# A change to a kernel

A Trainium2 kernel in raw Bass. Each change is traced through the code before it is run; then its result is given, and at the end why.

## The inputs

From the reference program:

~~~python
kernel_name = 'mk_adj_preln_d2_adj_r2_26a72e'
_drawn_inputs = setup_inputs
def setup_inputs(seed: int=0):
    np.random.seed(seed)
    _w = jnp.asarray
    def _rec_inputs():
        import jax
        import jax.numpy as jnp
        _gk = jax.random.key(seed)
        x = -0.000929 + 1 * jax.random.normal(jax.random.fold_in(_gk, 1), (8192, 128), jnp.float32)
        _a = jax.random.bernoulli(jax.random.fold_in(_gk, 2), 0.00195312, (8192, 8192))
        _a = jnp.logical_or(_a, jnp.swapaxes(_a, -1, -2))
        _a = jnp.logical_or(_a, jnp.eye(8192, dtype=bool))
        adj = _a.astype(jnp.int32)
        return (x, adj)
    x, adj = _rec_inputs()
    def _L0_gnn_setup():
        import jax, jax.numpy as jnp
        import numpy as np
        N = 4096
        IN = 128
        OUT = 128
        THR = 0.0001
        ALPHA = 0.2
        NEG = -1000000000.0
        key = jax.random.key(seed)
        k1, k2, k3, k4 = jax.random.split(key, 4)
        inp = jax.random.normal(k1, (N, IN), jnp.float32)
        W = jax.random.normal(k2, (IN, OUT), jnp.float32) * (1.414 * np.sqrt(2.0 / (IN + OUT)))
        a = jax.random.normal(k3, (2 * OUT, 1), jnp.float32) * (1.414 * np.sqrt(2.0 / (2 * OUT + 1)))
        adj = jax.random.randint(k4, (N, N), 0, 2, jnp.int32)
        return {'input': inp, 'W': W, 'a': a, 'adj': adj, 'M': N}
    _L0_gnn_all = _L0_gnn_setup()
    _L0_gnn_in = {k: v for k, v in _L0_gnn_all.items() if k in ('W', 'a')}
    del _L0_gnn_all
    def _L1_gnn_setup():
        import jax, jax.numpy as jnp
        import numpy as np
        ALPHA = 0.2
        NEG_INF = -9000000000000000.0
        key = jax.random.key(seed)
        k1, k2, k3, k4 = jax.random.split(key, 4)
        N, F_IN, F_OUT = (4096, 128, 128)
        h = jax.random.normal(k1, (N, F_IN), dtype=jnp.float32)
        adj = jax.random.randint(k2, (N, N), 0, 2, dtype=jnp.int32)
        W = jax.random.normal(k3, (F_IN, F_OUT), dtype=jnp.float32) * (1.414 / np.sqrt(F_IN))
        a = jax.random.normal(k4, (2 * F_OUT, 1), dtype=jnp.float32) * (1.414 / np.sqrt(2 * F_OUT))
        return {'h': h, 'adj': adj, 'W': W, 'a': a}
    _L1_gnn_all = _L1_gnn_setup()
    _L1_gnn_in = {k: v for k, v in _L1_gnn_all.items() if k in ('W', 'a')}
    del _L1_gnn_all
    return {'x': x, 'adj': adj, 'L0_gnn_W': _L0_gnn_in['W'], 'L0_gnn_a': _L0_gnn_in['a'], 'L1_gnn_W': _L1_gnn_in['W'], 'L1_gnn_a': _L1_gnn_in['a']}
def setup_inputs(seed=0):
    import zlib
    import numpy as np
    out = dict(_drawn_inputs(seed))
    spreads = {}
    factors = {'L1_gnn_a': 8.0}
    for name, (base, spread) in spreads.items():
        noise = np.random.default_rng([zlib.crc32(name.encode()), seed]).standard_normal(out[name].shape)
        drawn = base * np.exp(spread * noise) if base else spread * noise
        out[name] = jnp.asarray(drawn.astype(out[name].dtype))
    for name, factor in factors.items():
        out[name] = (out[name] * factor).astype(out[name].dtype)
    return out
~~~

## The kernel

This version passes the check below. Parts that the changes do not touch are left out, as marked.

~~~python
import math
from contextlib import ExitStack
import concourse.bass as bass
from concourse import mybir
ALU = mybir.AluOpType
ACT = mybir.ActivationFunctionType
AX = mybir.AxisListType
F32 = mybir.dt.float32
BF16 = mybir.dt.bfloat16
U8 = mybir.dt.uint8
U16 = mybir.dt.uint16
I32 = mybir.dt.int32
N = 8192
F = 128
# ... lines 15 to 17 left out
HZ = F + 3
# ... lines 19 to 24 left out
BP = P // 4
# ... lines 26 to 33 left out
XP = 8
XQ = 4
UN = 6
LEAD = 4
LOOPS = (T - LEAD) // UN
G = 8
GW = G * P
NG = T // G
BK = 4
HALVES = 2
COLS = 2
LC = N // BK // COLS
CT = T // COLS
SBT = 8
SUBS = CT // SBT
NSUB = T // SBT
PIECES = HALVES * BK * BK
ORDER = [3, 0, 1, 2, 4, 5, 6, 7]
KEPT = COLS * ORDER[0]
PASSES = list(range(NG * COLS)) + [KEPT + 1] + [COLS * g + c for g in ORDER[1:] for c in range(COLS)]
# ... lines 54 to 60 stand in the diff
HALF = 0.5
FAST_SPREAD = 85.0
REACH = 20.0
SHIFT = 30.0
MARGIN = 0.01
R_LIMIT = math.exp((1.0 - ALPHA) * REACH)
SMALL = 1e-30
NEVER = 1e30
def kernel_program(nc, x, adj, W0, a0, W1, a1, out):
    ctx = ExitStack()
    def sb(name, shape, dt=F32):
        return ctx.enter_context(nc.sbuf_tensor(name, shape, dt))
    def ps(name, cols):
        return ctx.enter_context(nc.psum_tensor(name, [P, cols], F32))
    sems = {}
    def sem(name):
        if name not in sems:
            sems[name] = ctx.enter_context(nc.semaphore(name))
        return sems[name]
    with ctx:
# ... lines 81 to 91 left out
        piece_rows = sb("piece_rows", [P, T * BK * COLS], I32)
        ident = sb("ident", [P, P])
        ones = sb("ones", [P, P])
        one_each = sb("one_each", [P, BP])
# ... lines 96 to 106 left out
        z_sums = sb("z_sums", [P, XP])
# ... lines 108 to 110 left out
        rows_of = sb("rows_of", [P, BK, P])
        cnt = [sb(f"cnt{i}", [P, BK, G, COLS]) for i in range(2)]
        quarter_counts = sb("quarter_counts", [P, BK, G])
        inv = sb("inv", [P, G])
        fl = sb("fl", [P, G])
# ... lines 116 to 146 left out
        psum = ps("psum", 8 * 512)
        def bank(i, banks=1):
# ... lines 149 to 156 left out
        d_mid = nc.dram_tensor("d_mid", [1, N], F32, kind="Internal").ap()
        edgesT = nc.dram_tensor("edgesT", [SUBS, P, SBT * GW], U8, kind="Internal").ap()
        packs = [part(h * CT * P, CT * P) for h in range(HALVES)]
        pack_bytes = [w.bitcast(U8).rearrange("p (a w k) -> p k a w", a=BK, k=BK) for w in packs]
        pack_words = [w.rearrange("p (a m j) -> p m a j", a=BK, j=BP) for w in packs]
        edges = part(2 * N, ER * SBT * GW // 4)
        edge_words = edges.rearrange("p (s b h i) -> p s h b i", s=ER, b=SBT, h=HALVES)
        edge_bytes = edges.bitcast(U8).rearrange("p (s b n k) -> p s b k n", s=ER, b=SBT, k=BK)
        edge_blocks = edges.bitcast(U8).rearrange("p (s w) -> p s w", s=ER)
        adj_in = [part(4 * N - (NA - i) * LC, LC).bitcast(I32) for i in range(NA)]
        assert 2 * N + ER * SBT * GW // 4 <= 4 * N - NA * LC
        adj_in_loaded = [sem(f"adj_in_loaded{i}") for i in range(NA)]
        masked = sem("masked")
        turned = sem("edges_turned")
        edges_stored = sem("edges_stored")
        adj_pieces = adj.rearrange("r (w n) -> (r w) n", n=LC)
        p = "p_"
# ... lines 174 to 180 stand in the diff
        Wa_done = sem(p + "Wa_done")
        W_ext_ready = sem(p + "W_ext_ready")
        var_ready = [sem(p + f"var_ready{i}") for i in range(2)]
        std_ready = [sem(p + f"std_ready{i}") for i in range(2)]
        z_ready = [sem(p + f"z_ready{i}") for i in range(2)]
        z_turned = [sem(p + f"z_turned{i}") for i in range(2)]
        zT_ready = [sem(p + f"zT_ready{i}") for i in range(2)]
        h_done = [sem(p + f"h_done{i}") for i in range(2)]
        h_kept = [sem(p + f"h_kept{i}") for i in range(2)]
        sd_kept = sem(p + "sd_kept")
        h1_stored = sem(p + "h1_stored")
        h1_loaded = sem(p + "h1_loaded")
        extremes_ready = sem(p + "extremes_ready")
        extremes_turned = sem(p + "extremes_turned")
        extreme_ready = sem(p + "extreme_ready")
        extreme_spread = sem(p + "extreme_spread")
        r_ready = sem(p + "r_ready")
# ... lines 198 to 234 left out
        x_all = part(N, N).rearrange("p (t f) -> p t f", f=F)
# ... lines 236 to 239 left out
        at += 4 * GW
        assert at <= 5 * N
        zTs = [yy, ye]
        r_diag = hr
        xo = hr
        sds = [sd_col, sd_next]
        ref = base
        D_next, rho_next, r_next = [sd_col[:].rearrange("p t k -> p (t k)")[:, i * T:(i + 1) * T] for i in range(3)]
        D_inv = invalid
        no_edges = lin
        mean_cols = hr[:, 0:P]
        TP = T // XP
        def tiles(ap):
            return ap.rearrange("p (t f) -> p t f", t=G)
        def eight_of(ap, i):
            return ap.rearrange("(g p t) f -> g p t f", g=NG, p=P)[i]
        def quarters(ap, i):
# ... lines 257 to 266 stand in the diff
            return bank(2 * (i % 2) if layer == 0 else 4 * (i % 2), 2)
        def h_ps(i, half):
# ... lines 269 to 278 stand in the diff
        spread_ps = bank(7)
        first_spread_ps = bank(7)[:, 2 * HZ:512]
        first_rT_ps = bank(6)[:, 2 * HZ:512]
        risk_ps = bank(6)
        spare_ps = bank(0)
        mean_ps = bank(7)
        def acc_tile(g, k):
            b = bank(g % 2 * (G // 2) + k // 2)
            return b[:, k % 2 * 256:k % 2 * 256 + FZ]
        def sums_of(g):
            four = bank(g % 2 * (G // 2), G // 2).rearrange("p (k c) -> p k c", c=256)
            return four[:, :, F]
        def counts_at(g):
            return bank(g % 2 * (G // 2))[:, 160:160 + G]
        def r_of(layer, g):
            row = g if layer == 0 else ORDER[g]
            return r_row[:, row * GW:(row + 1) * GW].rearrange("p (k n) -> p k n", k=BK)
        def piece(n):
            g, c = divmod(PASSES[n // PIECES], COLS)
            r = n % PIECES
            h, k, a = r // (BK * BK), r // BK % BK, r % BK
            return g, c, h, k, a
        def load_piece(pool, n):
# ... lines 302 to 304 left out
            column = ((g * G + 2 * k + h) * BK + a) * COLS + c
# ... lines 306 to 308 left out
        def mask_piece(act, n):
            g, c, h, k, a = piece(n)
            act.wait_ge(adj_in_loaded[n % NA], 16 * (n // NA + 1))
            if n >= PIECES and k == 0 and a == 0:
                act.wait_ge(turned, turn_number(n // PIECES - 1, h, SUBS - 1))
            into = cnt[g % 2][:, a, 2 * k + h, c:c + 1] if n < NG * COLS * PIECES else None
# ... lines 315 to 318 left out
        def place(turn, s):
            return (turn if turn < NG * COLS else turn + 1) * SUBS + s
        def slot(place):
            return place % ER
        def turn_edges(dve, turn, h, s):
            at = place(turn, s)
            if s == 0:
                dve.wait_ge(masked, turn * PIECES + (h + 1) * BK * BK)
# ... lines 327 to 330 left out
                .then_inc(turned, 1)
        def pool_fast(pool):
            steps = [0]
            def step(ins):
                steps[0] += 1
                ins.then_inc(index_made, 1)
                pool.wait_ge(index_made, steps[0])
            def indices(c, t0, t1):
                for b in range(BK):
                    q = slice(b * BP, (b + 1) * BP)
                    tt = slice((c * CT + t0) * BK * COLS, (c * CT + t1) * BK * COLS)
                    step(nc.gpsimd.iota(piece_rows[q, tt].rearrange("p (t a c) -> p t a c", a=BK, c=COLS),
                                        pattern=[[BP * (N // LC), t1 - t0], [N // LC * LC, BK], [BK, COLS]],
                                        base=b + (c * CT * P + t0 * BP) * (N // LC), channel_multiplier=N // LC))
            nc.gpsimd.memset(ident[:], 0.0).then_inc(ident_made, 1)
            pool.wait_ge(ident_made, 1)
            nc.gpsimd.affine_select(out=ident[:], in_=ident[:], compare_op=ALU.not_equal, fill=1.0,
# ... lines 348 to 363 stand in the diff
        def store_last(eng, half, which):
            eng.wait_ge(half_ready, half + 1)
            mine = slice(half * TP // 2, (half + 1) * TP // 2)
            for q, block in quarters(out, ORDER[NG - 1])[2 * which:2 * which + 2]:
                eng.dma_start(block[:, mine, :], tiles(xo)[q, mine]).then_inc(out_stored, 16)
        def sync_fast(sp):
            def load_weights(layer, W_in, a_in):
                sp.dma_start(W_exts[layer][:, 0:F], W_in).then_inc(w_loaded[layer], 16)
                sp.dma_start(a_threes[layer][:, 0:1], a_in[0:F, :]).then_inc(w_loaded[layer], 16)
                sp.dma_start(a_threes[layer][:, 1:2], a_in[F:2 * F, :]).then_inc(w_loaded[layer], 16)
            def store_kept(s):
                sp.wait_ge(turned, turn_number(KEPT, HALVES - 1, s))
                sp.dma_start(edgesT[s], edge_blocks[:, slot(place(KEPT, s))]).then_inc(edges_stored, 16)
            def load_kept(s):
                at = NG * NSUB + s
                sp.wait_ge(formed, (at - ER + 1) * SBT)
                sp.dma_start(edge_blocks[:, slot(at)], edgesT[s]).then_inc(edges_loaded, 16)
# ... lines 381 to 383 left out
            def load_xr(g):
                if g >= 1:
                    sp.wait_ge(z_turned[1], g)
                for q, block in quarters(x, g):
                    sp.dma_start(tiles(xr)[q], block).then_inc(xr_loaded, 16)
            def store_h1(i):
                sp.wait_ge(h_kept[1], 2 * (i + 1))
                sp.dma_start(h1_mid[i], ye).then_inc(h1_stored, 16)
            def load_h1(i):
                if i == 0:
                    sp.wait_ge(h1_stored, 16 * READY)
                sp.wait_ge(summed, (NG - 1) * T + (i + 1) * TP)
                sp.dma_start(h_all[:, part_of(1, i), 0:F], h1_mid[i].rearrange("p (t f) -> p t f", f=F))\
                    .then_inc(first_loaded if i == 0 else h1_loaded, 16)
            def store_r(no, t0, t1):
                sp.wait_ge(rows_ready, no + 1)
                sp.dma_start(r_mid.rearrange("o (t p) -> (o t) p", p=P)[t0:t1], r_rows[0:t1 - t0, :]).then_inc(r_stored, 16)
                sp.wait_ge(r_stored, 16 * (no + 1))
# ... lines 402 to 410 stand in the diff
            store_r(1, G, T)
            load_r(0, slice(GW, 3 * GW))
            load_xr(0)
            sp.wait_ge(formed, T // 2)
            load_r(1, slice(3 * GW, N))
            for g in range(1, NG - 1):
                store_x(g - 1)
                load_xr(g)
                store_h1(g - 1)
                if g == KEPT // COLS - 1:
                    for s in range(SUBS):
                        store_kept(s)
            load_h1(0)
            load_h1(1)
            store_r(2, 0, READY * TP)
            load_r(2, slice(0, READY * GW))
# ... lines 427 to 437 left out
            def store_out(g):
                sp.wait_ge(acc_read, NG + g + 1)
                for q, block in quarters(out, ORDER[g]):
                    sp.dma_start(block, tiles(xo)[q]).then_inc(out_stored, 16)
# ... lines 442 to 450 left out
            for g in range(NG):
                load_residual(g)
                if g >= 1:
                    store_out(g - 1)
            flagged = read_path(sp)
            for half in range(2):
                store_last(sp, half, 0)
            sp.wait_ge(out_stored, 16 * BK * (NG + 1))
            return flagged
        def scalar_fast(act):
            def deviation(layer, no, c):
                act.wait_ge(var_ready[layer], no + 1)
                nc.scalar.activation(std[:, c], var[:, c], ACT.Sqrt).then_inc(std_ready[layer], 1)
            def warm_up(i, function):
                nc.scalar.activation(warm[:, i:i + 1], ones[:, 0:1], function)
            def keep_first_zT(i):
# ... lines 467 to 475 stand in the diff
                    .then_inc(zT_ready[1], 1)
            def next_exps(t0, t1):
                d, c = sd_next[:, t0:t1, 1], slice(t0, t1)
                nc.scalar.activation(rho_next[:, c], d, ACT.Exp, scale=1.0 - ALPHA, bias=exp_bias[:, 1:2])
                nc.scalar.activation(r_next[:, c], sd_next[:, t0:t1, 0], ACT.Exp, scale=ALPHA - 1.0, bias=exp_bias[:, 1:2])\
                    .then_inc(next_ready, 1)
            def keep_sd(i, half):
                act.wait_ge(h_done[1], 2 * i + half + 1)
                ps = h_ps(i, half)
                nc.scalar.activation(sd_next[:, half_of(i, half), :], ps[:, :, F:F + 3], ACT.Identity)\
                    .then_inc(sd_kept, 1)
                if i >= 1:
                    nc.scalar.activation(D_next[:, half_of(i, half)], ps[:, :, F + 1], ACT.Exp, scale=ALPHA,
                                         bias=exp_bias[:, 0:1]).then_inc(D_next_ready, 1)
            def keep_first_h():
                act.wait_ge(x_stored, 16)
# ... lines 492 to 495 left out
            def keep_h(i):
                if i == 1:
                    act.wait_ge(ref_ready, 2)
                    act.wait_ge(sd_kept, 2)
                    nc.scalar.activation(D_next[:, part_of(1, 0)], sd_next[:, part_of(1, 0), 1], ACT.Exp, scale=ALPHA,
                                         bias=exp_bias[:, 0:1])
                if i < READY:
                    act.wait_ge(x_stored, 16 * (i + 1))
                for half in range(2):
                    keep_sd(i, half)
                    if i == READY:
                        act.wait_ge(summed, (NG - 1) * T + (READY + 1) * TP)
                    act.wait_ge(D_next_ready, 2 * i + half - 1)
                    for t in range(half * TP // 2, (half + 1) * TP // 2):
                        b = i * TP + t
                        into = tiles(ye)[:, t, :] if i < READY else h_all[:, b, 0:F]
                        last = nc.scalar.activation(into, h_ps(i, half)[:, t - half * TP // 2, 0:F], ACT.Identity,
                                                    scale=D_next[:, b:b + 1])
                    last.then_inc(h_kept[1], 1)
                act.wait_ge(sd_kept, 2 * (i + 1))
                next_exps(0 if i == 1 else i * TP, (i + 1) * TP)
# ... lines 517 to 519 left out
            def elu(g):
# ... lines 521 to 525 left out
                nc.scalar.activation(ye, yy, ACT.Relu, scale=-1.0).then_inc(y_neg_ready, 1)
                act.wait_ge(y_neg_ready, g + 1)
                nc.scalar.activation(ye, ye, ACT.Exp, scale=-1.0).then_inc(y_exp_ready, 1)
            def make_hr(g):
# ... lines 530 to 532 left out
                for t in range(G):
                    b = g * G + t
                    last = nc.scalar.activation(tiles(hr)[:, t, :], h_all[:, b, 0:F], ACT.Identity,
                                                scale=D_inv[:, b:b + 1])
                last.then_inc(hr_ready, 1)
            def first_r(t0, t1):
                nc.scalar.activation(r_col[:, t0:t1], sd_col[:, t0:t1, 0], ACT.Exp, scale=ALPHA - 1.0,
                                     bias=exp_bias[:, 1:2]).then_inc(r_ready, 1)
            def exps():
                d = sd_col[:, :, 1]
                act.wait_ge(first_sd_kept, 2)
                nc.scalar.activation(D_col[:], d, ACT.Exp, scale=ALPHA, bias=exp_bias[:, 0:1])
                nc.scalar.activation(rho_col[:], d, ACT.Exp, scale=1.0 - ALPHA, bias=exp_bias[:, 1:2])\
                    .then_inc(exps_ready, 1)
                first_r(G, T)
            def low_exps():
                act.wait_ge(low_known, 1)
                nc.scalar.activation(D_inv[:], sd_col[:, :, 1], ACT.Exp, scale=-ALPHA, bias=exp_bias[:, 2:3])
# ... lines 551 to 564 stand in the diff
                    keep_first_zT(zT_at[i])
# ... lines 566 to 572 stand in the diff
                for i in range(PIECES):
                    if s == COLS and i == 0:
                        low_exps()
                    if s % COLS == 0 and i == 8:
                        make_hr(s // COLS - 1)
                    if s % COLS == 0 and s >= 4 and i == 18:
                        deviation(1, s // COLS - 2, part_of(1, s // COLS - 2))
                    if s % COLS == 0 and s >= 4 and i == 29:
                        keep_zT(s // COLS - 2)
                    mask_piece(act, s * PIECES + i)
                    if s % COLS == 0 and s >= 4 and i == PIECES - 1:
                        if s == 4:
                            keep_first_h()
                        else:
                            keep_h(s // COLS - 2)
                    if s % COLS == 1 and s >= 3 and i == BK * BK:
                        elu((s - 3) // COLS)
# ... lines 590 to 592 left out
            deviation(1, NG - 1, part_of(1, NG - 1))
            for n in range((NG * COLS + 1) * PIECES, len(PASSES) * PIECES):
                if n == (NG * COLS + 1) * PIECES + 6:
                    keep_zT(NG - 1)
                if n == (NG * COLS + 1) * PIECES + 9:
                    keep_h(NG - 1)
# ... lines 599 to 604 left out
        def tensor_fast(pe):
            def join_counts(g):
                pe.wait_ge(quartered, g + 1)
                for a in range(BK):
                    last = nc.tensor.matmul(counts_at(g), rows_of[:, a, :], quarter_counts[:, a, :],
                                            start=False, stop=(a == BK - 1), skip_group_check=True)
# ... lines 611 to 621 left out
            def turn_z(layer, i):
                z = x_all[:, part_of(0, i), :] if layer == 0 else tiles(xr)
                pe.wait_ge(z_ready[layer], i + 1)
                if layer == 0 and i >= 2:
                    pe.wait_ge(zT_ready[0], i - 1)
                for t in range(TP):
                    last = nc.tensor.transpose(zT_ps(layer, i)[:, t * P:(t + 1) * P], z[:, t, :], ident[:])
                last.then_inc(z_turned[layer], 1)
            def products(layer, i):
                zT = zTs[i % 2] if layer == 0 else yy
                pe.wait_ge(zT_ready[layer], i + 1)
                for half in range(2):
                    if layer == 0 and i >= 1:
                        pe.wait_ge(h_kept[0], 2 * i - 1 + half)
                    for t in range(TP // 2):
# ... lines 637 to 641 left out
                        last = nc.tensor.matmul(into, zT[:, b * P:(b + 1) * P], W_exts[layer][:, 0:HZ],
                                                start=True, stop=True)
                    last.then_inc(h_done[layer], 1)
            def turn_extremes(no, into):
                pe.wait_ge(extremes_ready, no + 1)
                nc.tensor.transpose(into[0:3, 0:P], extremes, ident[:]).then_inc(extremes_turned, 1)
# ... lines 648 to 654 left out
            def sum_tiles(layer, g):
                for j in range(T):
# ... lines 657 to 670 left out
                    for k in range(G):
# ... lines 672 to 674 left out
                    if layer == 0:
                        if j == 44:
                            join_counts(g)
                        if g == 0 and j == 4:
                            turn_r(1, r_col, rT_ps, G, T)
                        if g == 0 and j == 12:
                            turn_extremes(1, spread_ps)
                        if g == 0 and j == 18:
                            spread_extremes(1, spread_ps)
                        if g == 2 and j == 16:
                            turn_extremes(2, spread_ps)
# ... lines 686 to 689 left out
                        if g >= 1 and j == 49:
                            turn_z(1, g - 1)
                        if g >= 1 and j == 53:
                            products(1, g - 1)
                    elif g == 0:
                        if j == 26:
                            turn_z(1, NG - 1)
                        if j == 30:
                            products(1, NG - 1)
                        if j == 41:
                            pe.wait_ge(h_kept[1], 2 * NG)
                            pe.wait_ge(mean_ready, 1)
                            nc.tensor.matmul(mean_ps[:, 0:F], mean_cols, W_exts[1][:, 0:F], start=True, stop=True)\
                                .then_inc(mean_done, 1)
                            pe.wait_ge(risk_ready, 1)
                            nc.tensor.matmul(risk_ps[:, 0:1], ones[:], flag[:, 0:1], start=True, stop=True)\
                                .then_inc(risk_spread, 1)
                        if j == 49:
                            turn_extremes(3, spread_ps)
                            turn_r(3, r_next, rT_ps[:, P:2 * P], READY * TP, T)
                        if j == 54:
                            spread_extremes(3, spread_ps)
            pe.wait_ge(ident_made, 2)
# ... lines 713 to 727 stand in the diff
                    turn_r(0, r_col, first_rT_ps, 0, G)
                    pe.wait_ge(rows_ready, 1)
                products(0, i)
            for g in range(NG):
                sum_tiles(0, g)
            for g in range(NG):
                sum_tiles(1, g)
            return read_path(pe)
        def vector_fast(dve):
            def link(ins):
                links[0] += 1
                ins.then_inc(chain, 1)
                dve.wait_ge(chain, links[0])
            def keep_WT(layer):
                dve.wait_ge(W_turned, layer + 1)
                nc.vector.tensor_copy(WT, bank(6)[:, 0:P]).then_inc(WT_ready, 1)
                dve.wait_ge(Wa_done, layer + 1)
                nc.vector.tensor_copy(W_exts[layer][:, F:F + 3], bank(7)[:, 0:3]).then_inc(W_ext_ready, 1)
# ... lines 746 to 755 left out
                link(nc.vector.scalar_tensor_tensor(var[:, c], tmp[:, c], F / 4.0, var[:, c], ALU.mult, ALU.add))
                nc.vector.tensor_scalar(var[:, c], var[:, c], 1.0 / F, EPS, ALU.mult, ALU.add)\
                    .then_inc(var_ready[layer], 1)
            def inverse(layer, no, c):
                dve.wait_ge(std_ready[layer], no + 1)
                link(nc.vector.reciprocal(rstd[:, c], std[:, c]))
                link(nc.vector.tensor_tensor(tmp[:, c], rstd[:, c], rstd[:, c], ALU.mult))
                link(nc.vector.tensor_tensor(tmp[:, c], tmp[:, c], var[:, c], ALU.mult))
                link(nc.vector.tensor_scalar(tmp[:, c], tmp[:, c], -0.5, 1.5, ALU.mult, ALU.add))
                link(nc.vector.tensor_tensor(rstd[:, c], rstd[:, c], tmp[:, c], ALU.mult))
            def normalise(layer, i, source, into, t0=0, t1=TP):
                for t in range(t0, t1):
                    b = i * TP + t
                    last = nc.vector.tensor_scalar(into[:, t, :], source[:, t, :], mean[:, b:b + 1],
                                                   rstd[:, b:b + 1], ALU.subtract, ALU.mult)
                if t1 == TP:
                    last.then_inc(z_ready[layer], 1)
# ... lines 773 to 787 stand in the diff
                    nc.vector.tensor_copy(h_all[:, half_of(i, half), :].rearrange("p (a t) c -> p a (t c)", a=2),
                                          first_h_ps(half)).then_inc(h_kept[0], 1)
            def keep_sd(t0, t1):
                return nc.vector.tensor_copy(sd_col[:, t0:t1, :], h_all[:, t0:t1, F:F + 3])
            def reduce_extremes(no, turned):
                dve.wait_ge(extremes_turned, no + 1)
                link(nc.vector.tensor_reduce(extreme[0:3, :], turned[0:3, 0:P], AX.X, ALU.max))
                nc.vector.tensor_scalar(extreme_diag[0:3, :], ident[0:3, 0:3], extreme[0:3, 0:1], None, ALU.mult)\
                    .then_inc(extreme_ready, 1)
            def keep_extremes(no):
                dve.wait_ge(extreme_spread, no + 1)
                nc.vector.tensor_copy(top[:], spread_ps[:, P:P + 1])
                nc.vector.tensor_copy(flag[:, 1:2], spread_ps[:, P + 2:P + 3])
                return nc.vector.tensor_scalar(low[:], spread_ps[:, P + 1:P + 2], -1.0, None, ALU.mult)
            def shifts(of):
                nc.vector.tensor_scalar(exp_bias[:, 0:1], of[:], -ALPHA, SHIFT, ALU.mult, ALU.add)
                return nc.vector.tensor_scalar(exp_bias[:, 1:2], of[:], ALPHA - 1.0, None, ALU.mult)
# ... lines 805 to 812 left out
            def find_reference(layer, step):
                spread = (first_spread_ps, spread_ps)[layer]
                if step == 0:
                    if layer == 0:
                        dve.wait_ge(h_kept[0], 2)
                        link(keep_sd(0, G))
                    else:
                        dve.wait_ge(sd_kept, 2)
                    nc.vector.tensor_reduce(extremes[:, 0:1], sds[layer][:, part_of(1, 0), 1], AX.X, ALU.max)\
                        .then_inc(extremes_ready, 1)
                elif step == 1:
                    reduce_extremes(2 * layer, spread)
                else:
                    dve.wait_ge(extreme_spread, 2 * layer + 1)
                    link(nc.vector.tensor_copy(ref[:], spread[:, P:P + 1]))
                    if layer == 0:
                        nc.vector.tensor_scalar(exp_bias[:, 2:3], ref[:], ALPHA, -SHIFT, ALU.mult, ALU.add)
                    else:
                        dve.wait_ge(low_ready, 1)
                    shifts(ref).then_inc(ref_ready, 1)
# ... lines 833 to 864 left out
            def scales(g):
                mine = slice(g * G, (g + 1) * G)
# ... lines 867 to 881 left out
            def finish_0(g, step):
                if step == 0:
                    scales(g)
                elif step == 1:
                    for k in range(G // 2):
                        scaled(g, k)
                elif step == 2:
                    for k in range(G // 2, G):
                        last = scaled(g, k)
                    last.then_inc(acc_read, 1)
                elif step == 3:
                    dve.wait_ge(y_exp_ready, g + 1)
                    link(nc.vector.scalar_tensor_tensor(ye, ye, -1.0, yy, ALU.add, ALU.max))
                elif step == 4:
                    dve.wait_ge(xr_loaded, 16 * BK * (g + 1))
                    nc.vector.tensor_tensor(ye, ye, xr, ALU.add).then_inc(out_ready, 1)
                elif step == 5:
                    dve.wait_ge(out_ready, g + 1)
                    link(statistics(tiles(ye), g))
                    variance(1, part_of(1, g))
                elif step == 6:
                    inverse(1, g, part_of(1, g))
                elif step == 7:
# ... lines 905 to 907 left out
            def add_means(g):
                dve.wait_ge(res_loaded, (g + 1) * 16)
                for k in range(G):
                    cols = slice(k * F, (k + 1) * F)
                    b = ORDER[g] * G + k
# ... lines 913 to 915 left out
            def finish_1(g):
# ... lines 917 to 919 left out
                if g >= 1:
                    dve.wait_ge(out_stored, g * 16 * BK)
                for k in range(G):
# ... lines 923 to 925 left out
                    if g == NG - 1 and k % (G // 2) == G // 2 - 1:
# ... lines 927 to 929 left out
            def form_tiles(layer, g, between):
                for j in range(T):
                    m = (layer * NG + g) * T + j
                    if m % SBT == 0:
                        if m // CT == NG * COLS:
                            dve.wait_ge(edges_loaded, 16 * SUBS)
                        else:
                            turn = m // CT if layer == 0 else m // CT - 1
# ... lines 938 to 940 left out
                    nc.vector.scalar_tensor_tensor(wTs[m % RING].rearrange("p (k n) -> p k n", k=BK), r_of(layer, g),
# ... lines 942 to 947 left out
            def turn_next(layer, g, j):
                chunk = (layer * NG + g) * COLS + j // CT + 1
                turn = chunk if layer == 0 else chunk - 1
                if j % CT in turn_at and chunk != NG * COLS and turn < len(PASSES):
                    h, s = turn_at[j % CT]
# ... lines 953 to 957 left out
            turn_late = {1: (1, 1), 3: (1, 2), 5: (1, 3)}
            finish_at = {5: 0, 7: 1, 9: 2, 34: 3, 36: 4, 37: 5, 44: 6, 45: 7, 46: 8}
            last_at = {5: 0, 7: 1, 9: 2, 12: 3, 13: 4, 14: 5, 20: 6, 21: 7, 22: 8}
            reference_at = {12: 0, 19: 1, 26: 2}
            nc.vector.memset(half_step[:], -HALF)
            nc.vector.memset(a_threes[0][:, 2:3], 1.0)
            nc.vector.memset(a_threes[1][:, 2:3], 1.0)
            nc.vector.memset(ones[:], 1.0).then_inc(set_up, 1)
            nc.vector.memset(extremes, 0.0)
            link(nc.vector.memset(rows_of[:], 0.0))
            dve.wait_ge(ident_made, 2)
            link(nc.vector.tensor_reduce(one_each[:], ident[:].rearrange("p (b i) -> p i b", b=BK), AX.X, ALU.add))
            for a in range(BK):
                nc.vector.tensor_copy(rows_of[:, a, a * BP:(a + 1) * BP], one_each[:])
            keep_WT(0)
            for i in range(XP // 2):
# ... lines 974 to 994 stand in the diff
            keep_h(2)
            limit_r(r_col, r_ready, 1, 0, G)
            dve.wait_ge(zT_ready[0], 4)
            keep_zT(4)
            keep_rows(0, first_rT_ps, G)
            normalise(0, 6, x_part(6), x_part(6))
            keep_h(3)
            keep_zT(5)
            normalise(0, 7, x_part(7), x_part(7))
            keep_h(4)
            keep_zT(6)
            turn_edges(dve, 0, 0, 0)
            turn_edges(dve, 0, 0, 1)
            keep_h(5)
            keep_zT(7)
            turn_edges(dve, 0, 0, 2)
            turn_edges(dve, 0, 0, 3)
            keep_h(6)
            keep_h(7)
            dve.wait_ge(h_kept[0], 2 * XP)
            keep_sd(G, T).then_inc(first_sd_kept, 2)
# ... lines 1016 to 1019 left out
            for g in range(NG):
                if g in (1, 3):
                    dve.wait_ge(r_loaded[g // 2], 16)
                def between(j):
                    fold_next(g, j)
                    if g == 0 and j == 1:
                        limit_r(r_col, r_ready, 2, G, T)
                    if g == 0 and j == 8:
                        keep_rows(1, rT_ps, T - G)
# ... lines 1029 to 1040 left out
                    if g == 2 and j in reference_at:
                        find_reference(1, reference_at[j])
# ... lines 1043 to 1054 left out
            for g in range(NG):
                if g == READY:
                    dve.wait_ge(r_loaded[3], 16)
                def between(j):
                    if g == 0 and j in last_at:
                        finish_0(NG - 1, last_at[j])
                    if g == 0 and j == 36:
                        nc.vector.tensor_reduce(flag[:, 0:1], at_risk[:], AX.X, ALU.max).then_inc(risk_ready, 1)
                        dve.wait_ge(zT_ready[1], NG)
# ... lines 1064 to 1091 left out
        def general_prepare(layer, x_in, W_in, a_in):
            first = layer == 0
            x_all = weights[0].rearrange("p (t f) -> p t f", f=F)
# ... lines 1095 to 1123 left out
            def wait(eng, sm, per_layer, value):
                eng.wait_ge(sm, layer * per_layer + value)
            x_loaded = [sem(n + f"x_loaded{i}") for i in range(XQ)]
# ... lines 1127 to 1151 left out
            def sync_rows(sp):
# ... lines 1153 to 1155 left out
                for i in range(XQ):
                    c = slice(i * TQ, (i + 1) * TQ)
                    sp.dma_start(x_all[:, c, :], x_view[:, c, :]).then_inc(x_loaded[i], 16)
# ... lines 1159 to 1168 left out
            def vector_rows(dve):
# ... lines 1170 to 1174 left out
                def variance(i):
                    wait(dve, x_loaded[i], 16, 16)
                    c = slice(i * TQ, (i + 1) * TQ)
                    for t in range(i * TQ, (i + 1) * TQ):
                        last = nc.vector.bn_stats(st[:, t, :], x_all[:, t, :])
# ... lines 1180 to 1197 left out
                def normalise(q):
                    for t in range(q * QT, (q + 1) * QT):
                        last = nc.vector.tensor_scalar(hn[:, t, :], x_all[:, t, :], mean[:, t:t + 1],
# ... lines 1201 to 1242 left out
            def scalar_rows(act):
# ... lines 1244 to 1255 left out
                for q in range(Q):
# ... lines 1257 to 1259 left out
                    nc.scalar.activation(hnT[q % 2], hn_ps[q % 2], ACT.Relu, accum_out=hn_sums[:, q:q + 1])\
# ... lines 1261 to 1304 left out
        def general_path(layer, x_in, x_to):
# ... lines 1306 to 1342 left out
            def steps(eng, step):
                for st in range(LEAD):
                    step(0, st)
                with eng.Fori(0, LOOPS) as it:
                    for r in range(UN):
                        step(it, LEAD + r)
                for st in range(LEAD + LOOPS * UN, T + 3):
                    step(0, st)
            def wait(eng, sm, it, per_step, value):
                if value > 0:
                    eng.wait_ge(sm, it * (UN * per_step) + value)
            def runs(st, lag):
                return 0 <= st - lag < T
            def wait_adj(eng, it, st, i):
                no = st * LK + i
                eng.wait_ge(adj_loaded[no % ADJS], it * (UN * LK // ADJS * 16) + (no // ADJS + 1) * 16)
            def wait_slot(eng, it, st, c):
                wait(eng, turned, it, U, (st - SLOTS) * U + (c + 1) * UC if st >= SLOTS else 0)
            def wait_moved(eng, it, st, u):
                if u < 0:
                    st, u = st - 1, u + U
                wait(eng, by_act, it, U, (st - 1) * U + u + 1 if st >= 1 else 0)
            def sync_rows(sp):
                def step(it, st):
# ... lines 1367 to 1385 left out
                steps(sp, step)
                for b in range(ACCS):
                    sp.wait_ge(stored[b], 16 * len(range(b, T, ACCS)))
            def scalar_rows(act):
# ... lines 1390 to 1395 left out
                def step(it, st):
                    for c in range(NC):
                        for u in range(c * UC, (c + 1) * UC):
                            move_unit(it, st, u)
                        if first and c == 1 and runs(st, 2):
                            wait(act, acc_read, it, 1, st - 1)
                            wait(act, rest_link, it, 2, (st - 3) * 2 + 1)
                            nc.scalar.activation(y_exp[:], y[:], ACT.Relu, scale=-1.0).then_inc(y_neg_ready, 1)
# ... lines 1404 to 1412 left out
                steps(act, step)
            def tensor_rows(pe):
# ... lines 1415 to 1436 left out
                def step(it, st):
# ... lines 1438 to 1445 left out
                steps(pe, step)
            def vector_rows(dve):
# ... lines 1448 to 1540 left out
                def step(it, st):
# ... lines 1542 to 1561 left out
                steps(dve, step)
# ... lines 1563 to 1565 left out
        def wait_in(eng, sm, it, per_group, value):
            if value > 0:
                eng.wait_ge(sm, it * (2 * per_group) + value)
        def groups_of(eng, groups, group):
            group(0, 0)
            group(0, 1)
            with eng.Fori(0, (groups - 4) // 2) as it:
# ... lines 1573 to 1579 left out
        stages = [general_prepare(0, x, W0, a0), general_path(0, x, x_mid),
                  general_prepare(1, x_mid, W1, a1), general_path(1, x_mid, out)]
        general_names = [name for name in sems if name.startswith("g_")]
        def general_if(eng, flagged, which):
            with eng.If(flagged > 0):
                eng.drain().then_inc(stage_done, 1)
                eng.wait_ge(stage_done, engines)
                for i, stage in enumerate(stages):
                    stage[which](eng)
                    eng.drain().then_inc(stage_done, 1)
                    eng.wait_ge(stage_done, engines * (i + 2))
                    if i == 1:
                        if which == 0:
                            for name in general_names:
                                eng.sem_clear(sems[name])
                            eng.drain().then_inc(cleared, 1)
                        eng.wait_ge(cleared, 1)
        with nc.Block() as block:
            @block.sync
            def _(sp):
                general_if(sp, sync_fast(sp), 0)
            @block.scalar
            def _(act):
                general_if(act, scalar_fast(act), 1)
            @block.tensor
            def _(pe):
                general_if(pe, tensor_fast(pe), 2)
            @block.vector
            def _(dve):
                general_if(dve, vector_fast(dve), 3)
            @block.gpsimd
# ... lines 1611 to 1632 left out
~~~

## The check

Each version is built for the chip and then run in the instruction-level simulator with its race detector on. The run must end, and the outputs must be finite and agree with the reference within bounds. A version can fail by a data race, a semaphore race, a deadlock, NaN or inf, wrong values, a read of memory that it has not written, or a refusal by the build. The simulator fills memory that was never written with NaN and refuses most reads of bytes that still belong to an earlier tile.

## Change 1, to the kernel above

~~~diff
--- before.py
+++ after.py
@@ -54,7 +54,7 @@
 NA = 6
 ER = 5
 RING = 4
-FIRST_R = 14
+FIRST_R = 13
 FOLDS = 8
 READY = NG - 2
 CB = CH // P
@@ -174,7 +174,7 @@
         ident_made = sem(p + "ident_made")
         index_made = sem(p + "index_made")
         set_up = sem(p + "vector_set_up")
-        x_loaded = [sem(p + f"x_loaded{i}") for i in range(XP // 2)]
+        x_loaded = [sem(p + f"x_loaded{i}") for i in range(XP)]
         w_loaded = [sem(p + f"w_loaded{i}") for i in range(2)]
         W_turned = sem(p + "W_turned")
         WT_ready = sem(p + "WT_ready")
@@ -257,10 +257,6 @@
             c, t = divmod(i * TP, CT)
             four = ap.rearrange("(c b t j) f -> c b j t f", c=COLS, b=BK, j=BP)
             return [(slice(b * BP, (b + 1) * BP), four[c, b, :, t:t + TP, :]) for b in range(BK)]
-        def eight_rows(pair, b):
-            c, q = divmod(2 * pair, XP // COLS)
-            parts = x.rearrange("(c b q m u) f -> c b m q (u f)", c=COLS, b=BK, q=XP // COLS, m=BP)
-            return parts[c, b, :, q:q + 2]
         def part_of(layer, i):
             return slice(i * TP, (i + 1) * TP)
         def zT_ps(layer, i):
@@ -269,10 +265,6 @@
             return bank(4 * (i % 2) + 2 * (1 - half), 2).rearrange("p (t c) -> p t c", c=256)[:, :, 0:HZ]
         def first_h_ps(half):
             return bank(4 + 2 * half, 2).rearrange("p (a c) -> p a c", c=512)[:, :, 0:2 * HZ]
-        def turned_rows(i, b):
-            return zT_ps(0, i).rearrange("f (u b t j) -> f b t j u", u=TP, b=BK, t=TP)[:, b]
-        def ordered_rows(zT, b):
-            return zT.rearrange("f (t b j u) -> f b t j u", u=TP, b=BK, t=TP)[:, b]
         def half_of(i, half):
             return slice(i * TP + half * TP // 2, i * TP + (half + 1) * TP // 2)
         rT_ps = bank(6)
@@ -348,16 +340,15 @@
                                     base=0, pattern=[[-1, P]], channel_multiplier=1).then_inc(ident_made, 1)
             pool.wait_ge(ident_made, 2)
             indices(0, 0, G)
+            indices(0, G, CT)
+            indices(1, 0, CT)
+            pool.wait_ge(x_loaded[XP // 4 - 1], 16 * BK)
             for n in range(len(PASSES) * PIECES):
                 load_piece(pool, n)
-                if n == PIECES + PIECES // 2:
-                    indices(0, G, CT)
-                    indices(1, 0, CT)
             return read_path(pool)
-        def load_x(eng, pair, which):
-            two = x_all[:, 2 * pair * TP:(2 * pair + 2) * TP, :].rearrange("p (i u) f -> p i (u f)", i=2)
-            for b in (2 * which, 2 * which + 1):
-                eng.dma_start(two[b * BP:(b + 1) * BP], eight_rows(pair, b)).then_inc(x_loaded[pair], 16)
+        def load_x(eng, i, which):
+            for q, block in quarters(x, i)[2 * which:2 * which + 2]:
+                eng.dma_start(x_all[q, part_of(0, i), :], block).then_inc(x_loaded[i], 16)
         def read_path(eng):
             eng.wait_ge(path_ready, 1)
             return eng.value_load(path[0:1, 0:1], min_val=0, max_val=1)
@@ -402,9 +393,10 @@
             def load_r(i, c):
                 sp.dma_start(r_row[:, c], r_mid[:, c].partition_broadcast(P)).then_inc(r_loaded[i], 16)
             load_weights(0, W0, a0)
-            for pair in range(XP // 2):
-                load_x(sp, pair, 0)
-            load_weights(1, W1, a1)
+            for i in range(XP):
+                load_x(sp, i, 0)
+                if i == 3:
+                    load_weights(1, W1, a1)
             sp.wait_ge(z_turned[0], 1)
             store_r(0, 0, G)
             load_r(4, slice(0, GW))
@@ -467,9 +459,7 @@
                 act.wait_ge(z_turned[0], i + 1)
                 if i >= 2:
                     act.wait_ge(h_done[0], 2 * (i - 1))
-                for b in range(BK):
-                    last = nc.scalar.activation(ordered_rows(zTs[i % 2], b), turned_rows(i, b), ACT.Relu)
-                last.then_inc(zT_ready[0], 1)
+                nc.scalar.activation(zTs[i % 2], zT_ps(0, i), ACT.Relu).then_inc(zT_ready[0], 1)
             def keep_zT(i):
                 act.wait_ge(z_turned[1], i + 1)
                 nc.scalar.activation(yy, zT_ps(1, i), ACT.Relu, accum_out=z_sums[:, i:i + 1])\
@@ -551,14 +541,14 @@
                 nc.scalar.activation(low_exp[:, 0:1], low[:], ACT.Exp, scale=ALPHA, bias=exp_bias[:, 0:1])
                 nc.scalar.activation(low_exp[:, 1:2], low[:], ACT.Exp, scale=1.0 - ALPHA, bias=exp_bias[:, 1:2])\
                     .then_inc(low_ready, 1)
-            zT_at = {3: 0, 4: 1, 7: 2, 8: 3}
-            for pair in range(XP // 2):
-                load_x(act, pair, 1)
+            zT_at = {4: 0, 6: 1, 10: 2, 12: 3}
+            for i in range(XP):
+                load_x(act, i, 1)
             act.wait_ge(set_up, 1)
             warm_up(0, ACT.Sqrt)
             deviation(0, 0, slice(0, T // 2))
             for i in range(PIECES):
-                if i == 6:
+                if i == 8:
                     deviation(0, 1, slice(T // 2, T))
                     warm_up(1, ACT.Exp)
                 if i in zT_at:
@@ -566,7 +556,7 @@
                 if i == FIRST_R:
                     act.wait_ge(ref_ready, 1)
                     first_r(0, G)
-                if i == PIECES - 2:
+                if i == PIECES - 1:
                     exps()
                 mask_piece(act, i)
             for s in range(1, NG * COLS + 1):
@@ -713,15 +703,16 @@
             pe.wait_ge(set_up, 1)
             turn_W(0)
             join_Wa(0)
-            turn_z(0, 0)
             turn_W(1)
             join_Wa(1)
+            turn_z(0, 0)
             pe.wait_ge(W_ext_ready, 2)
             for i in range(XP):
+                if i == 1:
+                    turn_extremes(0, first_spread_ps)
                 if i + 1 < XP:
                     turn_z(0, i + 1)
                 if i == 1:
-                    turn_extremes(0, first_spread_ps)
                     spread_extremes(0, first_spread_ps)
                     pe.wait_ge(ref_ready, 1)
                 if i == 3:
@@ -773,15 +764,13 @@
             def x_part(i):
                 return x_all[:, part_of(0, i), :]
             def first_statistics(i):
-                dve.wait_ge(x_loaded[i // 2], 16 * BK)
+                dve.wait_ge(x_loaded[i], 16 * BK)
                 return statistics(x_part(i), i)
             def keep_zT(i):
                 dve.wait_ge(z_turned[0], i + 1)
                 if i >= 2:
                     dve.wait_ge(h_done[0], 2 * (i - 1))
-                for b in range(BK):
-                    last = nc.vector.tensor_scalar(ordered_rows(zTs[i % 2], b), turned_rows(i, b), 0.0, None, ALU.max)
-                last.then_inc(zT_ready[0], 1)
+                nc.vector.tensor_scalar(zTs[i % 2], zT_ps(0, i), 0.0, None, ALU.max).then_inc(zT_ready[0], 1)
             def keep_h(i):
                 for half in range(2):
                     dve.wait_ge(h_done[0], 2 * i + half + 1)
@@ -974,21 +963,24 @@
                 last = first_statistics(i)
             link(last)
             variance(0, slice(0, T // 2))
+            keep_WT(1)
             first_statistics(4)
             inverse(0, 0, slice(0, T // 2))
             normalise(0, 0, x_part(0), x_part(0))
             normalise(0, 1, x_part(1), x_part(1))
-            keep_WT(1)
             first_statistics(5)
             first_statistics(6)
             link(first_statistics(7))
             variance(0, slice(T // 2, T))
+            keep_h(0)
+            find_reference(0, 0)
             normalise(0, 2, x_part(2), x_part(2))
+            find_reference(0, 1)
             normalise(0, 3, x_part(3), x_part(3))
+            find_reference(0, 2)
             inverse(0, 1, slice(T // 2, T))
             keep_h(0)
-            for step in range(3):
-                find_reference(0, step)
+            keep_h(1)
             normalise(0, 4, x_part(4), x_part(4))
             keep_h(1)
             normalise(0, 5, x_part(5), x_part(5))
~~~

### Trace

1. The hunks in order.
 - `FIRST_R` goes from 14 to 13, which moves the ACT slot of `first_r(0, G)`.
 - `x_loaded` becomes `XP` = 8 semaphores instead of 4.
 - `eight_rows`, `turned_rows` and `ordered_rows` are removed.
 - Pool: all three `indices` calls come first, followed by a wait on `x_loaded[1]` for 64. `load_x` now uses `quarters`.
 - SP: eight `load_x(sp, i, 0)` calls, with the layer 1 weights after i = 3.
 - ACT: one activation per `keep_first_zT`. `zT_at` is {4:0, 6:1, 10:2, 12:3}, the second deviation is at 8 and `exps` is at `PIECES - 1`.
 - PE: W(1) work precedes `turn_z(0, 0)`. `turn_extremes(0, …)` precedes `turn_z(0, 2)`.
 - DVE: per-tile load waits and one-op `keep_zT`.
 - DVE order: `keep_WT(1)` moves earlier, `keep_h(0)` is added before `find_reference(0, 0)`, the three reference steps are interleaved with `normalise`, and `keep_h(1)` is added before `normalise(0, 4)`.

2. Loads. `quarters` gives BK = 4 blocks. SP issues [0:2] and ACT issues [2:4], so each `x_loaded[i]` receives 4 × 16 = 64. `first_statistics(i)` waits for `16 * BK` = 64, and so does Pool on index `XP // 4 - 1` = 1. A full count means that the data has landed. The order in which the two queues finish does not matter, and Pool's wait depends on nothing that Pool produces.

3. Row order. Does removing the reordering copies permute rows? Previously x arrived with u inside a partition, and `ordered_rows` put columns into t, b, j, u order. Now a quarter block has shape [BP, TP, F] and lands in `x_all[q, part_of(0, i), :]`, the same mapping that `load_xr` and `store_out` use. The turned tile is already in (t, partition) order, so the plain copy `zTs[i % 2]` from `zT_ps(0, i)` carries the same layout. Its operands are 1024 F32 columns of two PSUM banks and an equal SBUF extent, on ACT or DVE, both of which may read PSUM.

4. Weights. PE does `turn_W(1)` and `join_Wa(1)` before `turn_z(0, 0)`. DVE reaches `keep_WT(1)` after `variance(0, first half)`, and nothing printed before that needs a turned z. The bodies of `turn_W` and `join_Wa` are left out. `pe.wait_ge(W_ext_ready, 2)` still precedes `products(0, 0)`, which reuses banks 6 and 7. No cycle appears.

5. Reference handshake. `products(0, 0)` writes the h banks and raises `h_done[0]` to 2. DVE's first `keep_h(0)` copies them out and `h_kept[0]` becomes 2.
 - Step 0 then raises `extremes_ready` to 1.
 - PE at i = 1 runs `turn_extremes`, which writes bank 7 columns from 262. DVE's bank 7 read finished before `extremes_ready`, because step 0 waits for `h_kept[0]` ≥ 2.
 - `turn_z(0, 2)` needs `z_ready[0]` ≥ 3, and `normalise(0, 2)` comes before step 1. It also needs `zT_ready[0]` ≥ 1, which ACT raises at i = 4.
 - Step 1 raises `extreme_ready`, PE spreads, and step 2 raises `ref_ready`.

 Could ACT block this? At 8 it waits for `var_ready[0]` ≥ 2, raised before the first `keep_h(0)`. At 13 it waits for `ref_ready`, which needs only zT 0 from ACT. The chain advances without a hang.

6. After step 2 the DVE list reads `inverse(0, 1, …)`, `keep_h(0)`, `keep_h(1)`, `normalise(0, 4)`, `keep_h(1)`, `normalise(0, 5)`. The lines `keep_h(0)` and `keep_h(1)` that stood there were kept as context, so each of the two calls now occurs twice. Is a second `keep_h(0)` only a repeat of the same copy?

7. Its body waits `dve.wait_ge(h_done[0], 2 * i + half + 1)`, which is 1 and then 2. Both were met long before. It then reads `first_h_ps(half)`: banks 4 and 5 for half 0, banks 6 and 7 for half 1. These banks do not depend on i, so every tile reuses them. The choice of `into` in `products` is partly left out, but `keep_h(i)` fetches every tile's product from these banks after that tile's `h_done`, so layer 0's products land there.

8. PE at the same time: `pe.wait_ge(ref_ready, 1)` passes, then `products(0, 1)` waits for `zT_ready[0]` ≥ 2 (ACT slot 6) and `h_kept[0]` ≥ `2 * i - 1 + half` = 1 for half 0 and 2 for half 1. The first `keep_h(0)` already supplied both. PE therefore writes banks 4–7 with tile 1 while DVE is in `inverse` and the second `keep_h(0)`.

9. Does anything between order them? `inverse(0, 1, …)` waits for `std_ready[0]` ≥ 2, from ACT's deviation at slot 8. ACT has by then waited only on `z_turned` for zT 0 and 1 and on x statistics, never on `h_done` of 3 or 4. In the other direction, PE's waits of 1 and 2 are met by the first copy alone. So no path leads from the second `keep_h(0)` read to the tile 1 write, or back. The PSUM page of the Trainium skill says a TensorE write against a VectorE access in one bank and quadrant, at once, is a collision that the chip does not arbitrate.

10. The damage continues. The second call raises `h_kept[0]` to 3 and 4, so `products(0, 2)`, which needs 3 and 4, is released before tile 1 is copied. It can overwrite the banks under `keep_h(1)`. The extra `keep_h(1)` adds two more, leaving the count four ahead. If PE wins, `h_all` for tile 0 receives tile 1's rows: finite but wrong values. The final `dve.wait_ge(h_kept[0], 2 * XP)` is a lower bound, and 20 increments satisfy 16, so the surplus causes no hang there.

11. Is it instead a semaphore race? `h_kept[0]` is incremented in layer 0 by DVE copies in queue order, so its increments are not contested by another engine. The fault is in the memory that the count was meant to protect.

12. Ranking: the unordered pair of steps 7 to 9 is met first, early in layer 0, and does not depend on luck for a detector that follows ordering. Wrong values come only after it. The forecast is a data race in PSUM banks 4–7, between the second `keep_h(0)` and `products(0, 1)`.

Verdict before the run: it fails with a data race (chance of passing: 3 in 100).

### Result

The version failed with a data race.

~~~text
PsumBankConflict: PSUM bank conflict (core 0): DVE READ(psum) and the earlier PE WRITE(psum) both use PSUM bank 4, partitions 0-31, and nothing orders them: the earlier instruction is PE instruction #40 and engine DVE is only synchronized with PE instructions through #38.
Prior Instruction I-4997 :  PE Matmult out=[dt.float32@psum_set+2179:[[4096, 128], [1, 131]]] in=[dt.float32@W_ext0_set:[[132, 128], [1, 131]], dt.float32@arena_set+40064:[[40960, 128], [1, 128]]] start_tensor_calc=True stop_tensor_calc=True tile_size=(128, 128) tile_position=(0, 0) 
Current Instruction I-18470 : DVE TensorCopy wait:S[p_h_done0]>=1 out=[dt.float32@h_all_set:[[8384, 128], [1, 524]]] in=[dt.float32@psum_set+2048:[[4096, 128], [512, 2], [1, 262]]]  update:S[p_h_kept0]++1
  Fil
~~~

## Trying a fix

Steps 6 to 10 found it: PE Matmult #40 writes bank 4 while the second `keep_h(0)`, waiting only for `p_h_done0` >= 1, reads it with DVE known through #38. Each tile needs exactly one copy, so one call of each pair must go: here both old duplicates, `keep_h(0)` and the later `keep_h(1)`.

~~~diff
--- before.py
+++ after.py
@@ -980,8 +980,6 @@
             find_reference(0, 2)
             inverse(0, 1, slice(T // 2, T))
-            keep_h(0)
             keep_h(1)
             normalise(0, 4, x_part(4), x_part(4))
-            keep_h(1)
             normalise(0, 5, x_part(5), x_part(5))
             keep_h(2)
~~~

One copy per tile leaves `h_kept[0]` at 2 until tile 1 is copied, so `products(0, 2)` waits for that copy, and the total returns to `2 * XP` = 16. `keep_h(1)` needs `h_done[0]` 3 and 4, which rest on `ref_ready` and ACT slot 6, both reachable earlier. The remaining risk is a fault hidden in the new load order, the left-out index lines or the layer 1 weight handshake; the printed counts show none. Chance of passing: 88 in 100.

The patched version passed the check.

The run confirms that one copy per tile removes the conflict and leaves no second fault in the simulator; the patched version was not run on a chip. The patch cures the fault, because each half of a layer 0 product after tile 0 again waits for the copy of the same half of the tile before it. It adds no ordering and keeps the rest of the change, the earlier `keep_h(1)` included. That placement and the deletion of its duplicate were not tested separately.

## Why change 1 failed

A count protects a buffer only if the value waited for is reached only after the last read of what the buffer held. In `products` the wait for `2 * i - 1 + half` assumes one `keep_h` per tile. Before the change, the single `keep_h(0)` made the wait cover the only read of tile 0. A chip is exposed too: the PSUM page of the Trainium skill says that a TensorE write and a VectorE read in one bank and quadrant at once are not arbitrated and raise an error (not run).

The trace in hindsight. Steps 6 to 9 decided it, and their conclusions hold. Two uses of "only" are too strong. In step 5, `ref_ready` also needs ACT's earlier `load_x` calls and its `deviation(0, 0, ...)`, through `inverse(0, 0, ...)`. Step 3 calls the move from `zT_ps(0, i)` a plain copy, but it also clamps negative values to zero, by `ACT.Relu` or by `ALU.max` with 0.0; the layout is as the step says. In step 9, ACT has also waited on `set_up` and, in `mask_piece`, on `adj_in_loaded`; neither is a wait on `h_done`. Step 7 left `into` in `products` partly unseen; the message settles it for the write it names, a PE write in bank 4 that reads `W_ext0`. Step 4 leaned on left-out bodies of `turn_W` and `join_Wa`; the patched version keeps that order and passed. Step 10's second fault, `products(0, 2)` released by the repeated copy, follows from the printed lines but was not reached by the message. In the patched version only `keep_h(1)` supplies counts 3 and 4. The pass also supports steps 2, 3 and 5, whose loads, row order and handshake it keeps.

To carry over. When a change moves a call that reads a buffer and increments its release count, check that the old call is gone: a second call reads after the buffer was released and pushes the count ahead of later waits.
